# A change to a kernel

A Trainium2 kernel in raw Bass. Each change is traced through the code before it is run; then its result is given, and at the end why.

## The inputs

From the reference program:

~~~python
kernel_name = 'mk_flamingo_gated_d2_seqx_r8_9a86ac'
~~~

The reference program's inputs, by name, type and shape:

~~~text
x: float32 [4, 256, 256]
ctx_512: float32 [4, 256, 64]
g_xattn: float32 [2]
g_ffn: float32 [2]
L0_xattn_W0: float32 [8, 64, 32]
L0_xattn_a_self0: float32 [8, 32]
L0_xattn_a_neigh0: float32 [8, 32]
L0_xattn_b0: float32 [8, 32]
L0_xattn_W1: float32 [8, 256, 32]
L0_xattn_a_self1: float32 [8, 32]
L0_xattn_a_neigh1: float32 [8, 32]
L0_xattn_b1: float32 [8, 32]
L0_ffn_gate_w: float32 [704, 256]
L0_ffn_up_w: float32 [704, 256]
L0_ffn_down_w: float32 [256, 704]
L0_ffn_gate_s: float32 [704]
L0_ffn_up_s: float32 [704]
L0_ffn_down_s: float32 [256]
L1_xattn_Wq: float32 [64, 64]
L1_xattn_Wk: float32 [64, 64]
L1_xattn_gamma_raw: float32 []
L1_ffn_gate_w: float32 [8, 256]
L1_ffn_w1: float32 [8, 512, 256]
L1_ffn_w2: float32 [8, 256, 512]
L1_ffn_w3: float32 [8, 512, 256]
~~~

## The kernel

This version passes the check below. Parts that the changes do not touch are left out, as marked.

~~~python
from contextlib import ExitStack
import concourse.bass as bass
from concourse import mybir
F32, I32, U32, BF16 = mybir.dt.float32, mybir.dt.int32, mybir.dt.uint32, mybir.dt.bfloat16
ALU = mybir.AluOpType
ACT = mybir.ActivationFunctionType
AX = mybir.AxisListType
P = 128
B, N, C = 4, 256, 256
T = B * N // P
D = 64
H, FO = 8, 32
WX = H * FO + 2 * H
INTER = 704
IT = -(-INTER // P)
FULL = INTER // P
TAIL = INTER - FULL * P
# ... lines 18 to 39 left out
def rows(ap):
    n = 1
    for s in ap.shape:
        n *= s
    flat = ap if len(ap.shape) == 1 else ap.rearrange("a b -> (a b)")
    return flat.rearrange("(a n) -> a n", a=1).to_broadcast([P, n])
def build(nc, x_in, ctxT_in, g_xattn, g_ffn, gamma, w0_in, w0T_in, b0_in, w1_in, w1T_in, a_in, b1_in,
          gw_in, uw_in, dw_in, gs_in, us_in, ds_in, wq_in, wk_in, rg_in, e1_in, e3_in, e2_in,
          out, force_general=False):
    xn3_dram = nc.dram_tensor("xn3_rows", [B * N, C], F32, kind="Internal").ap()
    f_dram = [nc.dram_tensor(f"graph_rows{b}", [N, C], F32, kind="Internal").ap() for b in range(B)]
    ctx = ExitStack()
    with ctx:
        def sb(name, shape, dt=F32):
            return ctx.enter_context(nc.sbuf_tensor(name, shape, dt))
        def sem(name):
            return ctx.enter_context(nc.semaphore(name))
        PS = ctx.enter_context(nc.psum_tensor("PS", [P, 8, 512], F32))
        ident = sb("ident", [P, P])
# ... lines 59 to 65 stand in the diff
        iota_c = sb("iota_c", [P, E])
        iota_w = sb("iota_w", [P, E])
        iota_b = sb("iota_b", [P, NL])
        iota_s = sb("iota_s", [P, SIDES * NO])
        token = sb("token", [P, 2, 2 * T])
        nhalf = sb("nhalf", [P, HT])
        node = sb("node", [P, 2])
        node16 = sb("node16", [P, 2], BF16)
        x = sb("x", [P, T, C])
        ctxT = sb("ctxT", [D, B * N])
        w0x = sb("w0x", [D, WX])
        w1x = sb("w1x", [P, 2, WX])
        b0 = sb("b0", [P, 2])
        b1 = sb("b1", [P, C])
        gates = sb("gates", [P, 5])
        tg = sb("tg", [P, 5])
        warm = sb("warm", [P, 1])
# ... lines 83 to 88 left out
        dw = e2[:, 5 * 1024:5 * 1024 + IT * C].rearrange("p (k n) -> p k n", k=IT)
        gs = sb("gs", [P, IT])
        us = sb("us", [P, IT])
        dsr = sb("dsr", [P, C])
        wq = sb("wq", [D, D])
        wk = sb("wk", [D, D])
# ... lines 95 to 97 left out
        hot = e1[:, 2 * 1024:3 * 1024].bitcast(BF16).rearrange("p (t c) -> p t c", t=T)
        hotT = e1[:, 3 * 1024:4 * 1024].bitcast(BF16).rearrange("p (b m c) -> p b m c", b=B, m=2)
        feat = e2[:, 2 * 1024:4 * 1024].rearrange("p (t c) -> p t c", t=T)
# ... lines 101 to 108 left out
        zb = sb("zb", [P, HT * C])
        zc = sb("zc", [P, HT * C])
        xn = sb("xn", [P, HT, C])
# ... lines 112 to 115 left out
        w0T = wbuf[:, 0, 0:2 * D].rearrange("p (k n) -> p k n", k=2)
        avec = wbuf[:, 0, 2 * D:2 * D + 4 * 2 * H].rearrange("p (l k n) -> p l k n", l=2, k=2)
        mix = wbuf[0:D, 0, 256:256 + D]
        w1T = wbuf[:, 1, :].rearrange("p (k n) -> p k n", k=2)
# ... lines 120 to 141 left out
        top = sb("top", [P, T, 8])
        lead = sb("lead", [P, T])
# ... lines 144 to 149 left out
        flag = sb("flag", [P, 3], I32)
        gctxT = sb("gctxT", [D, N])
# ... lines 152 to 158 left out
        gout = e1[:, 7 * 1024:7 * 1024 + 2 * C].rearrange("p (t c) -> p t c", t=2)
# ... lines 160 to 186 left out
        one8 = sb("one8", [P, E])
# ... lines 188 to 215 left out
        xgT = [hT[:, 5, q * C:(q + 1) * C].rearrange("p (k n) -> p k n", k=2) for q in range(2)]
        held1, held3 = [xnT[:, m].rearrange("p k n -> p (k n)") for m in range(2)]
        held2 = zb[:, :]
        x_loaded = [sem(f"x_loaded{h}") for h in range(2)]
        ctx_loaded = sem("ctx_loaded")
        w1_loaded = sem("w1_loaded")
        qk_loaded = sem("qk_loaded")
        gates_loaded = sem("gates_loaded")
# ... lines 224 to 228 left out
        consts = sem("consts")
        ones_ready = sem("ones_ready")
# ... lines 231 to 242 left out
        row_var_ready = sem("row_var_ready")
        row_dev_ready = sem("row_dev_ready")
        guess_ready = [sem(f"guess_ready{h}") for h in range(2)]
        row_counted = [sem(f"row_counted{h}") for h in range(2)]
        found_ready = sem("found_ready")
        lost_counted = sem("lost_counted")
        lost_ready = sem("lost_ready")
        full_search = [sem(f"full_search{h}") for h in range(2)]
        a2_ready = sem("a2_ready")
        a2T_done = sem("a2T_done")
        x3_ready = sem("x3_ready")
        attn_scales = sem("attn_scales")
# ... lines 255 to 260 stand in the diff
        hot_ready = sem("hot_ready")
        hotT_done = sem("hotT_done")
        hotT_copied = sem("hotT_copied")
        choice_done = sem("choice_done")
        choice_copied = sem("choice_copied")
        composed = sem("composed")
        index_ready = sem("index_ready")
        h0_done = sem("h0_done")
        h0_exp = sem("h0_exp")
        h0_ready = sem("h0_ready")
        feat_done = sem("feat_done")
        feat_exp = sem("feat_exp")
        token_ready = sem("token_ready")
# ... lines 274 to 316 left out
        w1_held = sem("w1_held")
        sides_ready = sem("sides_ready")
        ids_split = sem("ids_split")
        w3_held = sem("w3_held")
        w2_held = sem("w2_held")
        hhT_copied = sem("hhT_copied")
        y_done = sem("y_done")
        y_scaled = sem("y_scaled")
        sidx_set = sem("sidx_set")
        scattered = sem("scattered")
        CONSTS = 21
        HIDDEN_BANK = FEAT_BANK = (6, 4)
        SIM_BANK = (6, 7, 2, 3)
# ... lines 330 to 344 stand in the diff
                    ("ffn_up", 0, 4), ("ffn_up", 0, 5), ("turn_ffn", 2), ("turn_ffn", 3), ("ffn_up", 1, 0),
                    ("ffn_down", 0, 0), ("ffn_down", 0, 1), ("ffn_down", 1, 0), ("lost", 0), ("ffn_down", 1, 1), ("ffn_up", 1, 1),
                    ("kept", 0), ("ffn_up", 1, 2), ("ffn_up", 1, 3), ("ffn_up", 1, 4), ("turn_moe", 0), ("turn_moe", 1), ("ffn_up", 1, 5),
                    ("router", 0), ("router", 1), ("ffn_down", 2, 0), ("count", 0), ("ffn_down", 2, 1), ("list", 0),
                    ("ffn_down", 3, 0), ("ffn_down", 3, 1), ("lost", 1),
                    ("turn_x", 0), ("up1", 0), ("turn_x", 1), ("up3", 0),
                    ("up1", 1), ("kept", 1), ("turn_x", 2), ("up3", 1), ("down", 0),
                    ("up1", 2), ("turn_moe", 2), ("turn_x", 3), ("turn_moe", 3), ("up3", 2), ("router", 2), ("list", 1), ("router", 3), ("up1", 3), ("down", 1),
                    ("turn_x", 4), ("up3", 3), ("count", 1), ("down", 2),
# ... lines 354 to 362 stand in the diff
                     ("ffn_up", 1, 0), ("attn_scale", 0), ("ffn_up", 1, 1), ("attn_scale", 1), ("ffn_up", 1, 2),
                     ("norm_moe", 0), ("norm_moe", 1), ("ffn_up", 1, 3), ("ffn_up", 1, 4),
                     ("turn_moe", 0), ("turn_moe", 1), ("ffn_up", 1, 5), ("odds", 0),
                     ("copy_x", 0), ("attn_scale", 2), ("silu", 0), ("copy_x", 1), ("attn_scale", 3), ("silu", 1), ("copy_x", 2),
# ... lines 367 to 374 stand in the diff
                     ("ffn_up", 0, 1), ("index", 1), ("move", 1, 0), ("move", 1, 1),
                     ("ffn_up", 0, 2), ("add_graph", 1), ("norm_var", 1),
                     ("ffn_up", 0, 3), ("move", 2, 0), ("norm_ffn", 1),
                     ("ffn_up", 0, 4), ("move", 2, 1), ("ffn_up", 0, 5),
                     ("ffn_down", 0), ("attn_stats", 0), ("keep", 0), ("ffn_up", 1, 0), ("ffn_down", 1), ("attn_stats", 1),
                     ("attn_scale", 0), ("attn", 0), ("ffn_up", 1, 1), ("attn_scale", 1), ("attn_out", 0), ("moe_stats", 0),
                     ("attn_out", 1), ("moe_stats", 1), ("ffn_up", 1, 2), ("norm_moe", 0), ("norm_moe", 1), ("ffn_up", 1, 3),
                     ("ffn_up", 1, 4), ("ffn_up", 1, 5), ("choices", 0), ("choices", 1), ("onehots", 0), ("tokens", 0), ("ranks", 0),
                     ("ids", 0), ("odds", 0), ("ffn_down", 2),
                     ("attn_stats", 2), ("ffn_down", 3), ("attn_stats", 3), ("attn_scale", 2), ("keep", 1),
                     ("attn_scale", 3), ("gate", 0), ("attn", 1), ("attn_out", 2), ("moe_stats", 2),
                     ("attn_out", 3), ("moe_stats", 3), ("norm_moe", 2), ("spare", 0), ("norm_moe", 3), ("shares", 0), ("gate", 1),
                     ("choices", 2), ("coefs", 0), ("choices", 3), ("gate", 2),
# ... lines 388 to 398 left out
        LN = order(DVE_ORDER, ("norm_var", "attn_stats", "moe_stats"))
        XT = order(PE_ORDER, ("turn_ffn", "turn_moe"))
        HEAD_STEPS = 12
        PRE_STEPS, MID_STEPS, POST_STEPS = 8, 7, 6
        BATCH_STEPS = PRE_STEPS + MID_STEPS + POST_STEPS + 2 * H * HEAD_STEPS
# ... lines 404 to 411 left out
            return 1, j - E
        def expert_of(j):
            return EARLY[j] if j < E else LATE[j - E]
        def kept_in(j):
            return j % E if j < STATIC else 1
        block = ctx.enter_context(nc.Block())
        @block.sync
        def _(sp):
            xv = x_in.rearrange("(t p) c -> p t c", p=P)
            sp.dma_start(ctxT[:, :], ctxT_in).then_inc(ctx_loaded, 16)
            sp.dma_start(w0x[:, 0:H * FO], w0_in).then_inc(ctx_loaded, 16)
            sp.dma_start(x[:, 0:HT, :], xv[:, 0:HT, :]).then_inc(x_loaded[0], 16)
# ... lines 424 to 430 stand in the diff
                sp.dma_start(v[:, :], src).then_inc(ffn_loaded, 16)
            def load_expert(e):
                load_weights(e, ((e1, e1_in), (e3, e3_in), (e2, e2_in)))
            def load_weights(e, pieces):
                for w, src in pieces:
                    sp.dma_start(w[:, e * 1024:(e + 1) * 1024], src[e]).then_inc(experts_loaded[e], 16)
            def load_down():
                sp.dma_start(dw[:, 0:FULL, :], dw_in[0:FULL * P, :].rearrange("(k p) n -> p k n", p=P))\
                  .then_inc(ffn_loaded, 16)
                sp.dma_start(dw[P - TAIL:P, FULL, :], dw_in[FULL * P:INTER, :]).then_inc(ffn_loaded, 16)
                sp.dma_start(dsr[:, :], rows(ds_in)).then_inc(ffn_loaded, 16)
            for b in range(B):
                if b == 2:
                    load_down()
                sp.wait_ge(token_ready, b + 1)
                sp.dma_start(f_dram[b].rearrange("(t p) c -> p t c", p=P),
                             feat[:, 2 * b:2 * b + 2, :]).then_inc(feat_stored[b], 16)
            sp.dma_start(rg[:, :, :], rg_in.rearrange("(k p) n -> p k n", p=P)).then_inc(router_loaded, 16)
            sp.wait_ge(graph_over, HT)
            for e in range(2):
                load_expert(e)
            sp.wait_ge(graph_over, T)
            for e in (2, 3, 4, 7):
                load_expert(e)
            for p, (t, n) in enumerate(PARTS):
                if p == 2:
                    sp.wait_ge(ffn_u_done, 2 * FULL)
                    sp.wait_ge(ffn_g_done, 2 * IT)
                    for e in (5, 6):
                        load_weights(e, ((e1, e1_in), (e3, e3_in)))
                    sp.wait_ge(down_done, len(PARTS))
                    for e in (5, 6):
                        load_weights(e, ((e2, e2_in),))
                sp.wait_ge(x3_ready, p + 1)
                sp.dma_start(out.rearrange("(t p) c -> p t c", p=P)[:, t:t + n, :],
                             xr[:, t:t + n, :]).then_inc(out_stored[p], 16)
                sp.wait_ge(xn_ready, XT["turn_moe", p] + 1)
                sp.dma_start(xn3_dram.rearrange("(t p) c -> p t c", p=P)[:, t:t + n, :],
                             xn[:, t % HT:t % HT + n, :]).then_inc(rows_stored[p], 16)
            for p in range(len(PARTS)):
                sp.wait_ge(out_stored[p], 16)
                sp.wait_ge(rows_stored[p], 16)
        @block.gpsimd
        def _(pool):
            done = [0]
            def own(ins):
                done[0] += 1
                ins.then_inc(pool_done, 1)
                pool.wait_ge(pool_done, done[0])
            pool.memset(ones[:, :], 1.0).then_inc(ones_ready, 1)
            pool.memset(nhalf[:, :], -0.5).then_inc(consts, 1)
            pool.memset(one8[:, :], 1.0).then_inc(consts, 1)
            own(pool.memset(ident[:, :], 0.0))
            pool.affine_select(out=ident[:, :], in_=ident[:, :], compare_op=ALU.not_equal, fill=1.0,
                               base=0, pattern=[[-1, P]], channel_multiplier=1).then_inc(consts, 1)
# ... lines 486 to 493 stand in the diff
            own(pool.iota(iota_s[:, :], [[1, SIDES * NO]], base=1 - SIDES, channel_multiplier=0, **small))
            pool.iota(iota_q[:, :], [[FEW, QUEUES]], base=P, channel_multiplier=0, **small).then_inc(consts, 1)
            own(pool.iota(iota_w[:, :], [[-P, E]], base=E * P, channel_multiplier=0, **small))
            pool.memset(iota_w[:, 0:1], 0.0).then_inc(consts, 1)
            own(pool.iota(iota_c[:, :], [[P, E]], base=-P, channel_multiplier=0, **small))
            pool.memset(iota_c[:, 0:1], float((E - 1) * P)).then_inc(consts, 1)
            pool.iota(iota_b[:, :], [[1, NL]], base=0, channel_multiplier=0, **small).then_inc(consts, 1)
            pool.memset(Os[:, :, :, 0:HT - 1], 0.0).then_inc(consts, 1)
            for h in range(2):
                pool.iota(token[:, 0, h * 2 * HT:(h + 1) * 2 * HT], [[0, 2], [P, HT]], base=h * HT * P - PAD,
                          channel_multiplier=0, **small).then_inc(consts, 1)
            pool.iota(token[:, 1, :], [[0, 2 * T]], base=0, channel_multiplier=1, **small).then_inc(consts, 1)
            pool.memset(dw[0:P - TAIL, FULL, :], 0.0).then_inc(consts, 1)
            pool.memset(hT[0:P - TAIL, FULL, :], 0.0).then_inc(consts, 1)
            pool.wait_ge(consts, 3)
            pool.tensor_copy(ident16[:, :], ident[:, :]).then_inc(consts, 1)
            pool.memset(half_power[:, :], 0.5).then_inc(consts, 1)
            pool.memset(norms[:, :], 0.0).then_inc(consts, 1)
# ... lines 512 to 517 stand in the diff
            for n in range(SIDES):
                own(pool.memset(side_pad[n * FEW:(n + 1) * FEW, n:n + 1], 0.0))
                ins = own(pool.memset(side_pad[(1 - n) * FEW:(2 - n) * FEW, n:n + 1], float(PAD)))
            pool.sem_inc(sides_ready)
            def deviations(name, i):
                n = LN[name, i]
                first, tiles = PARTS[i] if name in ("attn_stats", "moe_stats") else (i * HT, HT)
                pool.wait_ge(var_ready, n + 1)
                pool.tensor_tensor(rstd[:, first:first + tiles], veps[:, first:first + tiles],
                                   nhalf[:, 0:tiles], ALU.pow).then_inc(rstd_ready, 1)
            def spread(h):
                cols = slice(h * HT, (h + 1) * HT)
                pool.wait_ge(row_var_ready, h + 1)
                pool.tensor_tensor(row_dev[:, cols], row_mv[:, cols, 1], half_power[:, cols], ALU.pow)\
                    .then_inc(row_dev_ready, 1)
            def gather_rows(b):
                pool.wait_ge(index_ready, b // 2 + 1)
                pool.wait_ge(feat_stored[b], 16)
                for t in range(2 * b, 2 * b + 2):
                    pool.sem_inc(pool_passed)
# ... lines 538 to 544 left out
            def gather(j):
# ... lines 546 to 553 left out
                pool.sem_inc(pool_passed)
# ... lines 555 to 558 left out
            def scatter(j):
# ... lines 560 to 569 left out
                pool.sem_inc(pool_passed)
# ... lines 571 to 574 left out
            def gather_over(v, q):
                pool.tensor_copy(gidx[q][:, :], ids[1][:, bass.ds(v + E, 1)]).then_inc(gidx_set, 1)
                pool.wait_ge(gidx_set, v + 1)
                pool.sem_inc(pool_passed)
# ... lines 579 to 582 left out
            def scatter_over(v, q):
# ... lines 584 to 587 left out
                for n in range(SIDES):
                    pool.wait_ge(scattered, v * 32 + 16 * (STATIC + 1 + n))
                    pool.sem_inc(pool_passed)
# ... lines 591 to 620 left out
                    pool.wait_ge(xgT_done, v + (STATIC + 3))
                    pool.wait_ge(gathered[1 - q], i * 16 + 16 * (3 + q))
                    gather_over(v + 3, 1 - q)
                    scatter_over(v, q)
            pool.wait_ge(scattered, pairs * 64 + 16 * (STATIC + 1))
            for q in range(2):
                pool.wait_ge(gathered[q], pairs * 16 + 16 * (4 - q))
        @block.scalar
        def _(act):
            copy = ACT.Copy
            act.dma_start(wq[:, :], wq_in).then_inc(qk_loaded, 16)
            act.dma_start(wk[:, :], wk_in).then_inc(qk_loaded, 16)
            act.dma_start(b0[:, :], b0_in).then_inc(b0_loaded, 16)
# ... lines 634 to 644 stand in the diff
            def queries(h):
                for q in range(2):
                    act.wait_ge(qk_done, q + 2)
                    act.activation(th[0:D, q, :], PS[0:D, 2 + q, :], copy).then_inc(qk_copied, 1)
            def sims(h):
                for q in range(2 * h, 2 * h + 2):
                    act.wait_ge(sim_done, q + 1)
                    act.activation(sim[:, 2 * q:2 * q + 2, :],
                                   PS[:, SIM_BANK[q], :].rearrange("p (a n) -> p a n", a=2),
# ... lines 654 to 660 stand in the diff
                act.activation(work[:, 0, 2 * H:6 * H], w1a, ACT.Square, accum_out=norms[:, 3:4]).then_inc(wa_copied, 1)
            def sum_x(h):
                act.wait_ge(x_loaded[h], 16)
                act.activation(half(a2, h), half(x, h), ACT.Square, accum_out=squares[:, h:h + 1])\
                    .then_inc(x_squared, 1)
            def sum_ctx(h):
                act.activation(hT[0:D, 0:2, :].rearrange("p k n -> p (k n)"), ctxT[:, :], ACT.Square,
                               accum_out=norms[0:D, 0:1])
            def sum_hidden(h):
                act.wait_ge(h0_ready, 2 * h + 2)
                col = (1, 4)[h]
                act.activation(xnT[:, h, :, :], h0T[:, :, h * HN:(h + 1) * HN], ACT.Square, accum_out=norms[:, col:col + 1])\
                   .then_inc(norms_ready, 1)
# ... lines 674 to 686 left out
            def graph_hot(h):
                for b in range(2):
                    act.wait_ge(hotT_done, 2 * h + b + 1)
                    act.activation(hotT[:, 2 * h + b, :, :], PS[:, HOT_BANK[h] + b, :].rearrange("p (m n) -> p m n", m=2),
                                   copy).then_inc(hotT_copied, 1)
            def choice(h):
                act.wait_ge(choice_done, h + 1)
                act.activation(chosen[:, h * HT:(h + 1) * HT], PS[:, HOT_BANK[h], 0:HT], copy).then_inc(choice_copied, 1)
            def hidden(h):
                if h == 0:
                    act.wait_ge(b0_loaded, 16)
                for k in range(2):
                    act.wait_ge(h0_done, 2 * h + k + 1)
                    act.activation(z[h][:, k * HN:(k + 1) * HN], PS[:, HIDDEN_BANK[h] + k, :], ACT.Exp,
                                   bias=b0[:, k:k + 1]).then_inc(h0_exp, 1)
            def graph_feat(h, p):
                act.wait_ge(feat_done, 2 * h + p + 1)
                act.activation(z[h][:, p * HN:(p + 1) * HN], PS[:, FEAT_BANK[h] + p, :], ACT.Exp).then_inc(feat_exp, 1)
            def gates_in(h):
                act.wait_ge(gates_loaded, 48)
                act.activation(tg[:, 0:4], gates[:, 0:4], ACT.Tanh)
                act.activation(tg[:, 4:5], gates[:, 4:5], ACT.Tanh, scale=0.5).then_inc(gates_tanh, 1)
            def general_path():
                with act.Fori(0, B) as b:
# ... lines 711 to 713 left out
                    for at in (PRE_STEPS, PRE_STEPS + H * HEAD_STEPS + MID_STEPS):
                        with act.Fori(0, H) as hd:
                            act.wait_ge(general, start + hd * HEAD_STEPS + (at + 6))
                            act.activation(gEa[:, 0, :], gEb[:, 0, :], ACT.Exp, bias=gnm[:, 0:1],
                                           accum_out=gsum[:, 0:1])
                            act.activation(gEa[:, 1, :], gEb[:, 1, :], ACT.Exp, bias=gnm[:, 1:2],
                                           accum_out=gsum[:, 1:2]).then_inc(general, 1)
                        act.wait_ge(general, start + (at + H * HEAD_STEPS + 2))
                        act.activation(gEb[:, :, :], gEa[:, :, :], ACT.Exp).then_inc(general, 1)
                act.wait_ge(general, 1 + B * BATCH_STEPS)
            def graph_check(h):
                act.wait_ge(flag_ready, 1)
                r = act.value_load(flag[0:1, 0:1], min_val=0, max_val=1)
# ... lines 727 to 740 left out
            def ffn_up(h, it):
                n = h * IT + it
                if n == 0:
                    act.wait_ge(scales_ready, 1)
                    act.activation(warm[:, :], tg[:, 0:1], ACT.Silu)
# ... lines 746 to 748 left out
                M, to = (P, 0) if it < FULL else (TAIL, P - TAIL)
                act.activation(th[to:to + M, n % 2, :], PS[0:M, n % 2, :], ACT.Silu,
# ... lines 751 to 769 left out
            def odds(h):
                act.wait_ge(d_ready, h + 1)
                act.activation(Ek[:, h, :, :, :].rearrange("p k t e -> p (k t e)"),
                               Dk[:, h, :, :, :].rearrange("p k t e -> p (k t e)"), ACT.Exp, scale=-1.0)\
                   .then_inc(ek_ready, 1)
                act.activation(warm[:, :], tg[:, 0:1], ACT.Silu)
# ... lines 776 to 793 left out
            def scale_y(j):
# ... lines 795 to 800 left out
                act.activation(yv[kept_in(j)], PS[:, Y_BANK, (j % 2) * C:(j % 2 + 1) * C], copy,
                               scale=coef[h][:, at:at + 1]).then_inc(y_scaled, 1)
            def scale_y_over(j, q):
                act.wait_ge(y_done, j + 1)
                act.activation(yv[q], PS[:, Y_BANK, q * C:(q + 1) * C], copy, scale=coef[1][:, bass.ds(j - E, 1)])\
                   .then_inc(y_scaled, 1)
            steps = dict(mix=mix_in, queries=queries, sims=sims, count=count, weights=weights, sigmoids=sigmoids,
                         sum_x=sum_x, sum_ctx=sum_ctx, sum_hidden=sum_hidden, hot=graph_hot, choice=choice,
                         hidden=hidden, feat=graph_feat, attn_scale=attn_scale, norm_moe=norm_moe, odds=odds, copy_x=copy_x, silu=silu, scale_y=scale_y,
                         gates=gates_in, graph_check=graph_check, turn_ffn=turn_ffn, ffn_up=ffn_up, turn_moe=turn_moe)
            for name, *at in ACT_ORDER:
# ... lines 812 to 833 left out
        def _(dve):
            done = [0]
            def own(ins):
                done[0] += 1
                ins.then_inc(dve_done, 1)
                dve.wait_ge(dve_done, done[0])
# ... lines 840 to 870 left out
            def guess_rows(h):
                cols = slice(h * HT, (h + 1) * HT)
                dve.wait_ge(row_dev_ready, h + 1)
                own(dve.scalar_tensor_tensor(out=guess[:, cols], in0=row_dev[:, cols], scalar=-GUESS,
                                             in1=row_mv[:, cols, 0], op0=ALU.mult, op1=ALU.subtract))
                dve.tensor_copy(bar[:, 0, cols], guess[:, cols]).then_inc(guess_ready[h], 1)
            def move(n, h):
# ... lines 878 to 882 left out
                own(dve.tensor_tensor(guess[:, cols], guess[:, cols], step[:, cols], ALU.subtract))
# ... lines 884 to 959 left out
            def keep(h):
                search(STEPS, h)
                dve.wait_ge(lost_counted, h + 1)
                dve.tensor_scalar(flag[:, 1 + h:2 + h], PS[:, 6, 0:1], 1.0, None, ALU.min).then_inc(lost_ready, 1)
                dve.wait_ge(lost_ready, h + 1)
                with dve.If(dve.value_load(flag[0:1, 1 + h:2 + h], min_val=0, max_val=1)):
# ... lines 966 to 970 left out
            def top_rows(h):
                dve.wait_ge(x_loaded[h], 16)
                for t in range(h * HT, (h + 1) * HT):
                    n = mark(dve.max(out=top[:, t, :], in_=x[:, t, :]))
                after(n)
            def hot_rows(h):
                for t in range(h * HT, (h + 1) * HT):
                    dve.tensor_scalar(hot[:, t, :], x[:, t, :], top[:, t, 0:1], None, ALU.is_ge)\
                       .then_inc(hot_ready, 1)
            def lead_check(h):
                own(dve.tensor_tensor(lead[:, :], top[:, :, 0], top[:, :, 1], ALU.subtract))
                dve.wait_ge(x_squared, 2)
                dve.tensor_scalar(far[:, :], squares[:, :], APART / C, APART * EPS, ALU.mult, ALU.add)
                own(dve.tensor_tensor(lead[:, :], lead[:, :], lead[:, :], ALU.mult))
                own(dve.tensor_tensor(apart[:, :].rearrange("p (a t) -> p a t", a=2),
                                      lead[:, :].rearrange("p (a t) -> p a t", a=2),
# ... lines 987 to 990 left out
            def graph_flag(h):
# ... lines 992 to 997 left out
                own(dve.scalar_tensor_tensor(out=sums[:, 6:7], in0=sums[:, 5:6], scalar=1.0, in1=sums[:, 7:8],
                                             op0=ALU.add, op1=ALU.subtract))
                dve.tensor_scalar(flag[:, 0:1], sums[:, 6:7], 1.0, None, ALU.min).then_inc(flag_ready, 1)
            def scale_down(h):
# ... lines 1002 to 1004 left out
                dve.tensor_tensor(dw[:, :, :], dw[:, :, :], dsr[:, :].unsqueeze(1).to_broadcast([P, IT, C]),
                                  ALU.mult).then_inc(dw_scaled, 1)
            def scales(h):
# ... lines 1008 to 1013 left out
            def hidden_elu(h):
                for k in range(2):
                    zk = z[h][:, k * HN:(k + 1) * HN]
                    dve.wait_ge(h0_exp, 2 * h + k + 1)
                    own(dve.tensor_scalar(zk, zk, 1.0, 1.0, ALU.min, ALU.subtract))
# ... lines 1019 to 1021 left out
            def feat_elu(h, p):
# ... lines 1023 to 1025 left out
                own(dve.tensor_scalar(zp, zp, 1.0, 1.0, ALU.min, ALU.subtract))
                dve.tensor_tensor(feat[:, t:t + 2, :].rearrange("p t c -> p (t c)"), PS[:, FEAT_BANK[h] + p, :], zp,
                                  ALU.max).then_inc(token_ready, 1)
            def index(h):
# ... lines 1030 to 1045 left out
            def general_path():
                g = general
                dve.memset(gnm[:, :], 0.0).then_inc(g, 1)
                def heads(start, at, b):
                    with dve.Fori(0, H) as hd:
                        k = start + hd * HEAD_STEPS + at
                        dve.wait_ge(g, k)
                        for m in range(2):
                            ins = dve.tensor_scalar(gD[:, m, :], ident[:, :],
                                                    gfeat[:, m, bass.ds(hd + (H * FO + H), 1)], None, ALU.mult)
                        ins.then_inc(g, 1)
                        dve.wait_ge(g, k + 2)
                        for m in range(2):
                            ins = dve.tensor_scalar(gEa[:, m, :], PS[:, 6, 0:N],
                                                    gfeat[:, m, bass.ds(hd + H * FO, 1)], None, ALU.add)
# ... lines 1061 to 1081 left out
                with dve.Fori(0, B) as b:
# ... lines 1083 to 1085 left out
                    for m in range(2):
                        ins = dve.bn_stats(gstat[:, m, :], flat[:, bass.ds(b * (2 * C) + m * C, C)])
# ... lines 1088 to 1099 left out
                    for m in range(2):
                        ins = dve.tensor_scalar(mask[:, m, :], flat[:, bass.ds(b * (2 * C) + m * C, C)], gmv[:, m, 0:1],
                                                grstd[:, m:m + 1], ALU.subtract, ALU.mult)
                    ins.then_inc(g, 1)
                    dve.wait_ge(g, start + 7)
                    dve.tensor_scalar(mask[:, :, :], mask[:, :, :], 1.0, BIG, ALU.subtract, ALU.mult).then_inc(g, 1)
                    heads(start, PRE_STEPS, b)
                    k = start + (PRE_STEPS + H * HEAD_STEPS)
# ... lines 1108 to 1122 left out
                    heads(start, PRE_STEPS + H * HEAD_STEPS + MID_STEPS, b)
                    k = start + (PRE_STEPS + 2 * H * HEAD_STEPS + MID_STEPS)
                    dve.wait_ge(g, k)
                    dve.tensor_tensor(gout[:, :, :], gout[:, :, :], b1[:, :].unsqueeze(1).to_broadcast([P, 2, C]),
# ... lines 1127 to 1134 left out
                    xb = flat[:, bass.ds(b * (2 * C), 2 * C)]
# ... lines 1136 to 1140 left out
            def graph_check(h):
                dve.wait_ge(flag_ready, 1)
                r = dve.value_load(flag[0:1, 0:1], min_val=0, max_val=1)
                with dve.If(r):
                    general_path()
            def normalise(t, tiles):
                for i in range(t, t + tiles):
                    ins = dve.tensor_scalar(xn[:, i % HT, :], xr[:, i, :], mv[:, i, 0:1], rstd[:, i:i + 1],
                                            ALU.subtract, ALU.mult)
# ... lines 1150 to 1184 left out
            def attn_scale(p):
                t, n = PARTS[p]
                deviations(LN["attn_stats", p])
                cols, to = slice(t, t + n), slice(t, t + n)
                own(dve.tensor_scalar(rs[:, 0, to], rstd[:, cols], cc[:, 2:3], None, ALU.mult))
                dve.scalar_tensor_tensor(out=rs[:, 1, to], in0=mv[:, cols, 0], scalar=-1.0, in1=rs[:, 0, to],
                                         op0=ALU.mult, op1=ALU.mult)
                own(dve.tensor_scalar(rs[:, 2, to], rs[:, 0, to], 1.0, None, ALU.add))
                dve.sem_inc(attn_scales)
            def attn_out(p):
# ... lines 1195 to 1197 left out
                dve.scalar_tensor_tensor(out=xp, in0=z[t // HT][:, (t % HT) * C:(t % HT + n) * C],
# ... lines 1199 to 1235 left out
            def odds(h):
                cols = slice(h * HT, (h + 1) * HT)
                for k in range(2):
                    ins = dve.tensor_tensor(Dk[:, h, k], mx8[:, cols, k].unsqueeze(2).to_broadcast([P, HT, E]), sc[:, cols, :],
                                            ALU.subtract)
                own(ins)
                dve.tensor_scalar(flat(Dk, h), flat(Dk, h), 0.0, None, ALU.max).then_inc(d_ready, 1)
            def shares(h):
# ... lines 1244 to 1261 left out
                own(dve.tensor_tensor(rest[:, h], mk[:, h], parts[:, h, 0], ALU.subtract))
                own(dve.tensor_copy(parts[:, h, 1], rest[:, h]))
                own(dve.tensor_tensor(parts[:, h, 2], rest[:, h], parts[:, h, 1], ALU.subtract))
# ... lines 1265 to 1287 left out
            def places(to, at, n):
                for m in range(0, n, 4):
                    dve.tensor_tensor(to[:, m:m + 4, :], iota_p[:, :].unsqueeze(1).to_broadcast([P, 4, P]),
# ... lines 1291 to 1303 left out
            def spare_slots(h):
                own(dve.tensor_scalar(cap[:, :], tally[:, 0, :, HT], float(P), None, ALU.min))
                dve.tensor_tensor(spare[:, :], tally[:, 0, :, HT], cap[:, :], ALU.subtract)
                own(dve.tensor_tensor(slot[:, 0], tally[:, 0, :, 0:HT], cap[:, :].unsqueeze(2).to_broadcast([P, E, HT]),
                                      ALU.subtract))
# ... lines 1309 to 1311 left out
            def ranks_late():
# ... lines 1313 to 1319 left out
                own(dve.tensor_tensor_scan(incl[:, :], one8[:, :], nblk[:, :], 0.0, ALU.mult, ALU.add))
                own(dve.tensor_tensor(base[:, :], incl[:, :], nblk[:, :], ALU.subtract))
# ... lines 1322 to 1377 left out
            steps = dict(onehots=onehots, odds=odds, shares=shares, tokens=tokens, ranks=ranks, spare=spare_slots, ids=take_ids,
                         coefs=coefs, experts=experts, gate=gate, top=top_rows, hot=hot_rows, lead=lead_check, flag=graph_flag, add_graph=add_graph, spread=spread, guess=guess_rows,
                         move=move, keep=keep, attn_scale=attn_scale, attn_out=attn_out, scales=scales, index=index, scale_down=scale_down,
                         hidden_elu=hidden_elu, feat_elu=feat_elu, graph_check=graph_check, norm_var=norm_var,
                         norm_ffn=norm_ffn, ffn_up=ffn_up, ffn_down=ffn_down, attn_stats=attn_stats, attn=attn, moe_stats=moe_stats, norm_moe=norm_moe,
                         choices=choices)
            for stage in DVE_ORDER:
# ... lines 1385 to 1392 left out
            def hold(to, w, at, ready):
                dve.tensor_copy(to, w[:, bass.ds(at, 1024)]).then_inc(ready, 1)
# ... lines 1395 to 1410 left out
                    hold(held1, e1, ahead, w1_held)
                    dve.wait_ge(y_done, j - 1)
                    gate_block(j, q)
                    hold(held3, e3, ahead, w3_held)
                    dve.wait_ge(y_done, j)
                    hold(held2, e2, here, w2_held)
        @block.tensor
        def _(pe):
            def open_clock_gate(n, bank):
                for _ in range(n):
                    pe.matmul(PS[:, bank, 0:P], ones[:, :], ones[:, :], start=True, stop=True)
            def stay_warm(n, bank):
# ... lines 1423 to 1428 stand in the diff
                for q in range(2):
                    pe.matmul(PS[0:D, 2 + q, :], mix, ctxT[:, q * 512:(q + 1) * 512],
                              start=True, stop=True).then_inc(qk_done, 1)
            def sims(h):
                pe.wait_ge(qk_copied, 3)
                pe.wait_ge(token_ready, 2)
                for t in range(h * HT, (h + 1) * HT):
                    b = t // 2
                    mm = pe.matmul(PS[:, SIM_BANK[b], (t % 2) * N:(t % 2 + 1) * N],
                                   th[0:D, t // HT, (t % HT) * P:(t % HT + 1) * P],
                                   ctxT[:, b * N:(b + 1) * N], start=True, stop=True)
                    if t % 2:
# ... lines 1441 to 1452 stand in the diff
                if h == 0:
                    pe.wait_ge(ctx_loaded, 16 * 2)
                for k in range(2):
                    pe.matmul(PS[:, HIDDEN_BANK[h] + k, :], w0x[:, k * P:(k + 1) * P], ctxT[:, h * HN:(h + 1) * HN],
                              start=True, stop=True).then_inc(h0_done, 1)
            def graph_feat(h, p):
# ... lines 1459 to 1468 stand in the diff
            def graph_hot(h):
                for b in range(2):
                    pe.wait_ge(hot_ready, HT * h + 2 * b + 2)
                    for m in range(2):
                        for n in range(2):
                            mm = pe.matmul(PS[:, HOT_BANK[h] + b, m * 256 + n * P:m * 256 + (n + 1) * P],
                                           hot[:, h * HT + 2 * b + n, m * P:(m + 1) * P], ident16[:, :],
                                           start=True, stop=True)
                    mm.then_inc(hotT_done, 1)
            def choice(h):
                pe.wait_ge(hotT_copied, 2 * h + 2)
                for i in range(HT):
# ... lines 1481 to 1484 left out
            def compose(h):
# ... lines 1486 to 1492 left out
            def general_path():
                g = general
                def heads(start, at):
                    with pe.Fori(0, H) as hd:
                        k = start + hd * HEAD_STEPS + at
                        pe.wait_ge(g, k + 1)
                        for m in range(2):
                            mm = pe.matmul(PS[:, 6, m * P:(m + 1) * P], ones[:, :], gD[:, m, :], start=True, stop=True)
# ... lines 1501 to 1513 left out
                with pe.Fori(0, B) as b:
# ... lines 1515 to 1521 left out
                    k = start + (PRE_STEPS + H * HEAD_STEPS)
# ... lines 1523 to 1534 left out
                    heads(start, PRE_STEPS + H * HEAD_STEPS + MID_STEPS)
                pe.wait_ge(g, 1 + B * BATCH_STEPS)
            def graph_flag(h):
                pe.wait_ge(norms_ready, 2)
                pe.wait_ge(wa_copied, 1)
                pe.wait_ge(lead_ready, 1)
                pe.wait_ge(token_ready, 2)
                pe.matmul(PS[:, FLAG_BANK, FLAG_AT:FLAG_AT + 6], ones[:, :], norms[:, :], start=True, stop=True)\
                  .then_inc(bad_counted, 1)
            def graph_check(h):
                pe.wait_ge(flag_ready, 1)
                r = pe.value_load(flag[0:1, 0:1], min_val=0, max_val=1)
                with pe.If(r):
                    general_path()
            def turn_ffn(q):
# ... lines 1550 to 1558 left out
                if q == 1:
                    pe.wait_ge(ffn_loaded, 16 * 7)
                    pe.wait_ge(wa_copied, 1)
# ... lines 1562 to 1587 left out
            def lost(h):
# ... lines 1589 to 1592 left out
                pe.matmul(PS[:, 6, 0:1], ones[:, :], found[:, 1, 2 * h + 1:2 * h + 2], start=True, stop=True)\
# ... lines 1594 to 1623 left out
            def count(h):
# ... lines 1625 to 1629 left out
                to = PS[:, COUNT_BANK[h], 0:E * (HT + 1)].rearrange("p (e t) -> p e t", e=E)
                for s in range(HT):
                    mm = pe.matmul(to[:, :, 0:HT], before[:, :] if s == 0 else ones[:, :], Os[:, h, :, HT - 1 - s:2 * HT - 1 - s],
                                   start=(s == 0), stop=(s == HT - 1))
                for t in range(HT):
                    mm = pe.matmul(to[:, :, HT], ones[:, :], Os[:, h, :, HT - 1 + t], start=(t == 0), stop=(t == HT - 1))
# ... lines 1636 to 1684 left out
            def down(j):
# ... lines 1686 to 1691 left out
                for f in range(F // P):
                    mm = pe.matmul(PS[:, Y_BANK, q * C:(q + 1) * C], hh[q][:, f * P:(f + 1) * P],
                                   W2[expert_of(j)][:, f * C:(f + 1) * C], start=(f == 0), stop=(f == F // P - 1))
# ... lines 1695 to 1714 left out
            def down_over(o, q, at):
# ... lines 1716 to 1718 left out
                for k in range(4):
                    for n in range(SIDES):
                        mm = pe.matmul(PS[side(n), Y_BANK, q * C:(q + 1) * C], hhT[q][:, k * P + n * FEW:k * P + (n + 1) * FEW],
                                       held2[:, k * C:(k + 1) * C] if n else e2[:, bass.ds(at + k * C, C)],
                                       start=(k == 0), stop=(k == 3))
                mm.then_inc(y_done, 1)
            steps = dict(count=count, list=block_list, turn_x=turn_x, up1=up1, up3=up3, down=down, mix=mix_weights, queries=queries, sims=sims, weights=weights, hidden=hidden, feat=graph_feat,
                         hot=graph_hot, choice=choice, compose=compose, stay_warm=stay_warm,
                         flag=graph_flag, graph_check=graph_check, turn_ffn=turn_ffn, ffn_up=ffn_up, ffn_down=ffn_down, lost=lost, kept=kept,
                         turn_moe=turn_moe, router=router)
            pe.wait_ge(ones_ready, 1)
            open_clock_gate(WARM_UP, 7)
            pe.wait_ge(consts, CONSTS)
            for name, *at in PE_ORDER:
# ... lines 1733 to 1768 left out
def kernel(**inputs):
# ... lines 1770 to 1778 left out
    def by_head(layer):
        a = np.zeros((H, FO, 2, H), i["L0_xattn_a_self0"].dtype)
        for n, name in enumerate(("self", "neigh")):
            for h in range(H):
                a[h, :, n, h] = i[f"L0_xattn_a_{name}{layer}"][h]
        return a.reshape(H * FO, 2 * H)
# ... lines 1785 to 1787 left out
    arrays = {
        "x_in": i["x"].reshape(B * N, C),
        "ctxT_in": i["ctx_512"].reshape(B * N, D).T,
        "g_xattn": i["g_xattn"], "g_ffn": i["g_ffn"], "gamma": i["L1_xattn_gamma_raw"].reshape(1),
        "w0_in": i["L0_xattn_W0"].transpose(1, 0, 2).reshape(D, H * FO),
        "w0T_in": i["L0_xattn_W0"].transpose(0, 2, 1).reshape(H * FO, D),
        "b0_in": i["L0_xattn_b0"].reshape(2, P).T,
        "w1_in": i["L0_xattn_W1"].transpose(1, 0, 2).reshape(C, H * FO),
        "w1T_in": i["L0_xattn_W1"].transpose(0, 2, 1).reshape(H * FO, C),
# ... lines 1797 to 1808 left out
    args.append(nc.dram_tensor(_OUT, [B * N, C], F32, kind="ExternalOutput").ap())
    build(nc, *args)
    r = run(nc, [arrays], core_ids=[0])
    return r.results[0][_OUT].reshape(B, N, C)
~~~

## The check

Each version is built for the chip and then run in the instruction-level simulator with its race detector on. The run must end, and the outputs must be finite and agree with the reference within bounds. A version can fail by a data race, a semaphore race, a deadlock, NaN or inf, wrong values, a read of memory that it has not written, or a refusal by the build. The simulator fills memory that was never written with NaN and refuses most reads of bytes that still belong to an earlier tile. The race detector takes semaphore waits and drains, with what follows from them, as order. Queue order serves between TensorE's matmuls and transposes, except in the row-tile case below; on another engine it does not order a compute instruction's write after an earlier compute instruction's read, whatever the distance. It also counts as data races, when nothing orders them, two engines on one PSUM bank and 32-partition quadrant, reads included; two matmuls from different row tiles of one tiling mode into one bank and quadrant; and two Pool instructions in which different Q7 cores both read or both write the same 16 partitions, the cores being counted from each operand's start partition. A wait on an engine's compute instruction covers its earlier compute instructions. Most reads of SBUF or PSUM bytes last written under another tensor's name are refused, padding included.

## Change 1, to the kernel above

~~~diff
--- before.py
+++ after.py
@@ -59,7 +59,9 @@
         ident16 = sb("ident16", [P, P], BF16)
         ones = sb("ones", [P, P])
         before = sb("before", [P, P])
-        first_row = sb("first_row", [P, P])
+        bias_rows = sb("bias_rows", [P, P], BF16)
+        bias_parts = sb("bias_parts", [P, C], BF16)
+        bias_rest = sb("bias_rest", [P, C])
         iota_p = sb("iota_p", [P, P])
         iota_e = sb("iota_e", [P, E])
         iota_q = sb("iota_q", [P, QUEUES])
@@ -255,6 +257,7 @@
         x2_scaled = sem("x2_scaled")
         norm_scales = sem("norm_scales")
         wa_done = sem("wa_done")
+        bias_ready = sem("bias_ready")
         wa_copied = sem("wa_copied")
         scales_ready = sem("scales_ready")
         dw_scaled = sem("dw_scaled")
@@ -330,15 +333,15 @@
         FLAG_BANK, FLAG_AT = 7, 0
         FFN_TURN_BANK = 6
         HOT_BANK = (0, 6)
-        WARM_UP = 14
+        WARM_UP = 10
         PARTS = tuple((t, 2) for t in range(0, T, 2))
         TURN_BANK = (6, 7, 5, 7)
         KEPT_BANK = 6
         COUNT_BANK = (0, 5)
         LIST_AT = ((2, 0), (6, C), (7, 0), (5, 0))
         Y_BANK = 6
-        PE_ORDER = [("hidden", 0), ("hidden", 1), ("stay_warm", 5, 3), ("feat", 0, 0), ("hot", 0), ("feat", 0, 1), ("choice", 0),
-                    ("mix", 0), ("stay_warm", 3, 3), ("compose", 0), ("feat", 1, 0), ("weights", 0), ("flag", 0), ("feat", 1, 1),
+        PE_ORDER = [("hidden", 0), ("hidden", 1), ("weights", 0), ("stay_warm", 1, 3), ("feat", 0, 0), ("hot", 0), ("feat", 0, 1), ("choice", 0),
+                    ("mix", 0), ("stay_warm", 3, 3), ("compose", 0), ("feat", 1, 0), ("flag", 0), ("feat", 1, 1),
                     ("queries", 0), ("stay_warm", 6, 6), ("graph_check", 0), ("sims", 0), ("sims", 1),
                     ("turn_ffn", 0), ("turn_ffn", 1),
                     ("ffn_up", 0, 0), ("hot", 1), ("ffn_up", 0, 1), ("choice", 1), ("compose", 1), ("ffn_up", 0, 2), ("ffn_up", 0, 3),
@@ -354,9 +357,9 @@
                     ("up1", 4), ("turn_x", 5), ("up3", 4), ("down", 3),
                     ("up1", 5), ("turn_x", 6), ("up3", 5), ("list", 2), ("down", 4),
                     ("up1", 6), ("turn_x", 7), ("up3", 6), ("down", 5)]
-        ACT_ORDER = [("hidden", 0), ("sum_x", 0), ("hidden", 1), ("sum_ctx", 0), ("sum_hidden", 0), ("feat", 0, 0), ("hot", 0),
+        ACT_ORDER = [("hidden", 0), ("sum_x", 0), ("hidden", 1), ("sum_ctx", 0), ("sum_hidden", 0), ("weights", 0), ("feat", 0, 0), ("hot", 0),
                      ("gates", 0), ("sum_x", 1), ("feat", 0, 1), ("choice", 0), ("mix", 0), ("sum_hidden", 1), ("feat", 1, 0),
-                     ("weights", 0), ("feat", 1, 1), ("queries", 0), ("graph_check", 0), ("sims", 0), ("sims", 1),
+                     ("feat", 1, 1), ("queries", 0), ("graph_check", 0), ("sims", 0), ("sims", 1),
                      ("turn_ffn", 0), ("turn_ffn", 1), ("ffn_up", 0, 0), ("hot", 1), ("count", 0, 0), ("ffn_up", 0, 1), ("choice", 1),
                      ("count", 0, 1), ("ffn_up", 0, 2), ("count", 1, 0), ("ffn_up", 0, 3), ("count", 1, 1), ("ffn_up", 0, 4),
                      ("sigmoids", 0), ("ffn_up", 0, 5), ("turn_ffn", 2), ("turn_ffn", 3), ("sigmoids", 1),
@@ -367,8 +370,8 @@
                      ("norm_moe", 2), ("norm_moe", 3), ("turn_moe", 2), ("silu", 2), ("copy_x", 3), ("turn_moe", 3), ("scale_y", 0),
                      ("silu", 3), ("scale_y", 1), ("copy_x", 4), ("scale_y", 2), ("silu", 4), ("odds", 1), ("copy_x", 5), ("scale_y", 3),
                      ("silu", 5), ("copy_x", 6), ("scale_y", 4), ("silu", 6), ("copy_x", 7), ("scale_y", 5)]
-        DVE_ORDER = [("hidden_elu", 0), ("top", 0), ("hot", 0), ("feat_elu", 0, 0), ("hidden_elu", 1), ("feat_elu", 0, 1), ("index", 0),
-                     ("top", 1), ("lead", 0), ("scales", 0), ("flag", 0), ("graph_check", 0),
+        DVE_ORDER = [("hidden_elu", 0), ("top", 0), ("hot", 0), ("top", 1), ("feat_elu", 0, 0), ("hidden_elu", 1), ("feat_elu", 0, 1), ("index", 0),
+                     ("lead", 0), ("scales", 0), ("flag", 0), ("graph_check", 0),
                      ("add_graph", 0), ("norm_var", 0), ("feat_elu", 1, 0),
                      ("norm_ffn", 0), ("feat_elu", 1, 1), ("hot", 1), ("spread", 0), ("spread", 1), ("guess", 0),
                      ("ffn_up", 0, 0), ("guess", 1), ("scale_down", 0),
@@ -424,7 +427,9 @@
             sp.dma_start(w1x[:, :, 0:H * FO], w1_in.rearrange("(k p) n -> p k n", p=P)).then_inc(w1_loaded, 16)
             sp.dma_start(b1[:, :], rows(b1_in)).then_inc(w1_loaded, 16)
             sp.dma_start(x[:, HT:T, :], xv[:, HT:T, :]).then_inc(x_loaded[1], 16)
-            sp.wait_ge(x_loaded[1], 16)
+            sp.dma_start(gates[:, 0:2], rows(g_xattn)).then_inc(gates_loaded, 16)
+            sp.dma_start(gates[:, 2:4], rows(g_ffn)).then_inc(gates_loaded, 16)
+            sp.dma_start(gates[:, 4:5], rows(gamma)).then_inc(gates_loaded, 16)
             for w, src in ((gw, gw_in), (uw, uw_in)):
                 sp.dma_start(w[:, :, :], src.rearrange("(k p) n -> p k n", p=P)).then_inc(ffn_loaded, 16)
             for v, src in ((gs, gs_in), (us, us_in)):
@@ -486,8 +491,10 @@
             own(pool.memset(before[:, :], 1.0))
             pool.affine_select(out=before[:, :], in_=before[:, :], compare_op=ALU.is_gt, fill=0.0,
                                base=0, pattern=[[1, P]], channel_multiplier=-1).then_inc(consts, 1)
-            own(pool.memset(first_row[:, :], 0.0))
-            pool.memset(first_row[0:1, :], 1.0).then_inc(consts, 1)
+            own(pool.memset(bias_rows[:, :], 0.0))
+            for n in range(3):
+                own(pool.memset(bias_rows[32 * n:32 * n + 1, :], 1.0))
+            pool.sem_inc(consts)
             small = dict(allow_small_or_imprecise_dtypes=True)
             pool.iota(iota_p[:, :], [[1, P]], base=0, channel_multiplier=0, **small).then_inc(consts, 1)
             pool.iota(iota_e[:, :], [[1, E]], base=0, channel_multiplier=0, **small).then_inc(consts, 1)
@@ -512,6 +519,13 @@
             own(pool.iota(node[:, :], [[P, 2]], base=0, channel_multiplier=1, **small))
             pool.tensor_copy(node16[:, :], node[:, :]).then_inc(consts, 1)
             pool.wait_ge(consts, CONSTS)
+            pool.wait_ge(w1_loaded, 16 * 2)
+            own(pool.tensor_copy(bias_parts[:, :], b1[:, :]))
+            own(pool.tensor_tensor(bias_rest[:, :], b1[:, :], bias_parts[:, :], ALU.subtract))
+            own(pool.tensor_copy(bias_parts[32:64, :], bias_rest[32:64, :]))
+            own(pool.tensor_copy(bias_parts[64:P, :], bias_rest[64:P, :]))
+            own(pool.tensor_tensor(bias_rest[64:P, :], bias_rest[64:P, :], bias_parts[64:P, :], ALU.subtract))
+            pool.tensor_copy(bias_parts[64:P, :], bias_rest[64:P, :]).then_inc(bias_ready, 1)
             bound = pool.to_reg(B * N - 1)
             half_bound = pool.to_reg(HN - 1)
             last_node = pool.to_reg(N - 1)
@@ -634,11 +648,9 @@
             act.dma_start(w1T, w1T_in.rearrange("(k p) n -> p k n", p=P)).then_inc(logits_loaded, 16)
             act.dma_start(avec, a_in.rearrange("l (k p) n -> p l k n", p=P)).then_inc(logits_loaded, 16)
             act.dma_start(w0T, w0T_in.rearrange("(k p) n -> p k n", p=P)).then_inc(logits_loaded, 16)
-            act.dma_start(gates[:, 0:2], rows(g_xattn)).then_inc(gates_loaded, 16)
-            act.dma_start(gates[:, 2:4], rows(g_ffn)).then_inc(gates_loaded, 16)
-            act.dma_start(gates[:, 4:5], rows(gamma)).then_inc(gates_loaded, 16)
+            act.wait_ge(ones_ready, 1)
+            act.activation(warm[:, :], ones[:, 0:1], ACT.Exp)
             act.wait_ge(consts, CONSTS)
-            act.activation(warm[:, :], one8[:, 0:1], ACT.Exp)
             def mix_in(h):
                 act.wait_ge(qk_done, 1)
                 act.activation(mix, PS[0:D, 2, 0:D], copy).then_inc(qk_copied, 1)
@@ -654,7 +666,7 @@
                                    copy, scale=1.0 / 16.0).then_inc(sim_copied, 1)
             def weights(h):
                 act.wait_ge(wa_done, 1)
-                w0a, w1a = PS[0:D, 1, 0:2 * H], PS[:, 1, 2 * H:6 * H]
+                w0a, w1a = PS[0:D, 2, 0:2 * H], PS[:, 2, 2 * H:6 * H]
                 act.activation(w0x[:, H * FO:WX], w0a, copy)
                 act.activation(w1x[:, :, H * FO:WX], w1a.rearrange("p (k n) -> p k n", k=2), copy)
                 act.activation(work[0:D, 0, 0:2 * H], w0a, ACT.Square, accum_out=norms[0:D, 2:3])
@@ -1423,6 +1435,7 @@
                 open_clock_gate(n, bank)
             def mix_weights(h):
                 pe.wait_ge(qk_loaded, 32)
+                pe.wait_ge(wa_copied, 1)
                 pe.matmul(PS[0:D, 2, 0:D], wq[:, :], wk[:, :], start=True, stop=True).then_inc(qk_done, 1)
             def queries(h):
                 pe.wait_ge(qk_copied, 1)
@@ -1441,12 +1454,11 @@
                         mm.then_inc(sim_done, 1)
             def weights(h):
                 pe.wait_ge(logits_loaded, 48)
-                pe.wait_ge(hotT_copied, 2)
                 for k in range(2):
-                    pe.matmul(PS[0:D, 1, 0:2 * H], w0T[:, k, :], avec[:, 0, k, :], start=(k == 0), stop=(k == 1))
+                    pe.matmul(PS[0:D, 2, 0:2 * H], w0T[:, k, :], avec[:, 0, k, :], start=(k == 0), stop=(k == 1))
                 for f in range(2):
                     for k in range(2):
-                        mm = pe.matmul(PS[:, 1, (f + 1) * 2 * H:(f + 2) * 2 * H], w1T[:, k, f * P:(f + 1) * P],
+                        mm = pe.matmul(PS[:, 2, (f + 1) * 2 * H:(f + 2) * 2 * H], w1T[:, k, f * P:(f + 1) * P],
                                        avec[:, 1, k, :], start=(k == 0), stop=(k == 1))
                 mm.then_inc(wa_done, 1)
             def hidden(h):
@@ -1459,10 +1471,11 @@
                 pe.wait_ge(h0_ready, 2 * h + 2)
                 if h == 0 and p == 0:
                     pe.wait_ge(w1_loaded, 16 * 2)
+                    pe.wait_ge(bias_ready, 1)
                 for i in range(2):
                     t = h * HT + 2 * p + i
                     to = PS[:, FEAT_BANK[h] + p, i * C:(i + 1) * C]
-                    pe.matmul(to, first_row[:, :], b1[:, :], start=True, stop=False)
+                    pe.matmul(to, bias_rows[:, :], bias_parts[:, :], start=True, stop=False)
                     for k in range(2):
                         mm = pe.matmul(to, h0T[:, k, t * P:(t + 1) * P], w1x[:, k, 0:C], start=False, stop=(k == 1))
                 mm.then_inc(feat_done, 1)
~~~

### Trace

1. The hunks, in order.
- Buffers: `first_row` (512 B per partition) goes. `bias_rows` [128,128] BF16 (256 B), `bias_parts` [128,256] BF16 (512 B) and `bias_rest` [128,256] F32 (1024 B) come.
- New semaphore `bias_ready`.
- `WARM_UP` 14 to 10. PE order: `weights` moves to third place, and the first `stay_warm` drops from 5 to 1 (bank 3).
- ACT order: `weights` moves ahead of `("feat", 0, 0)`. DVE order: `("top", 1)` moves ahead of `("feat_elu", 0, 0)`.
- SP: the wait on `x_loaded[1]` goes; three `gates` DMAs come from ACT.
- Pool: `bias_rows` memsets, `pool.sem_inc(consts)`, and six bias instructions.
- ACT: the warm-up Exp reads `ones` after `ones_ready`. `weights` reads PSUM bank 2 instead of 1.
- PE: `mix_weights` gains `wait_ge(wa_copied, 1)`; `weights` uses bank 2 and loses `wait_ge(hotT_copied, 2)`; `graph_feat` waits `bias_ready` and uses the new bias operands.

2. Space grows by 256 + 512 + 1024 - 512 = 1280 B per partition. Many allocations are left out, so the total cannot be formed.

3. Does `consts` still reach exactly 21? The printed increments are nhalf 1, one8 2, ident 3, before 4, bias_rows 5 (`pool.sem_inc(consts)`), iota_p 6, iota_e 7, iota_q 8, iota_w 9, iota_c 10, iota_b 11, Os 12, token 13, 14 and 15, dw 16, hT 17, ident16 18, half_power 19, norms 20, node16 21. The count agrees with `CONSTS = 21`.

4. Can the sequencer's `sem_inc` run ahead of the memsets? Each of the four memsets is inside `own`, which ends with `pool.wait_ge(pool_done, done[0])`. When `sem_inc` runs, all of them have completed, and so have the earlier `consts` increments on Pool. The first three increments, which `pool.wait_ge(consts, 3)` needs, all come before it. No wait can be met by a different increment.

5. Is `bias_rows` correct and free of Pool core races? The full memset of 0.0 uses cores by their own partitions. The trips n = 0, 1, 2 then write rows 0, 32 and 64, each counted from core 0. Row 32 was written by core 2 before and row 64 by core 4, but a wait stands between each pair. Rows 0, 32 and 64 hold 1.0, the rest 0.

6. Bias chain on Pool. `pool.wait_ge(w1_loaded, 16 * 2)` is the full count of the two DMAs `w1x` and `b1` printed for that semaphore, so `b1` has landed on all 128 partitions.
- Instruction 1: parts = bf16(b1), all rows.
- Instruction 2: rest = b1 - parts, all rows.
- Instruction 3: parts[32:64] = bf16(rest).
- Instruction 4: parts[64:128] = bf16(rest).
- Instruction 5: rest[64:128] -= parts[64:128].
- Instruction 6: parts[64:128] = bf16(rest), with `bias_ready`.

Row 0 holds the high part, row 32 the middle and row 64 the low. Instructions 3 and 4 start at partitions 32 and 64, so their cores differ from those of 1 and 2; each is preceded by an `own` wait. Instruction 6 has no `own` after it, but the following Pool work (`to_reg`, `side_pad`) does not name these tensors, and the first `side_pad` memset writes only partitions 0 to 63, which instruction 6 does not touch, and has an `own` wait of its own. All operands are in SBUF, and casts from F32 to BF16 on Pool already occur in `ident16`. No accumulation into a BF16 output happens.

7. Value of the bias matmul: bias_rows.T @ bias_parts gives, for every output row, high + middle + low. The other 125 rows multiply finite numbers by 0. Three 8-bit significands cover the F32 significand closely. Both operands are BF16, K is 128, N is 256 and the output is F32 in half a bank. The next matmuls with `start=False` accumulate F32 products into the same columns. The flags are unchanged from `start=True, stop=False`, and the two groups i = 0, 1 run one after the other, so the bank-wide clearing of the written bits that the Trainium skill's PSUM page describes reaches no open group.

8. Who orders those operand reads? PE waits `consts, CONSTS` before its order list, covering `bias_rows`; `pe.wait_ge(bias_ready, 1)` in the first `graph_feat` covers `bias_parts`, and later feats follow it on the same queue. Closed.

9. Bank 2 at the new place of `weights`. Before it PE has written bank 7 (warm-up), banks 6 and 7 (`hidden` 0) and 4 and 5 (`hidden` 1). Nothing has touched bank 2. The first group writes columns 0:16 on 64 partitions, closed at k = 1; the second 16:32; the third 32:48. A later `start=True` clears bits but not data, and each earlier group is complete. `wa_done` is on the last matmul, and matmuls complete in program order.

10. While ACT reads bank 2 for four activations, can PE write it? Next on PE are `stay_warm` (bank 3), feat (bank 6), hot (banks 0 and 1), feat (bank 7), choice (bank 0), then mix into bank 2. Mix has `pe.wait_ge(wa_copied, 1)`, raised by the last of the four activations. That wait covers the earlier ACT reads, so the bank conflict is closed. `queries` comes later, behind `qk_copied`.

11. Does anything lean on the removed `hotT_copied` wait? It protected bank 1, which `weights` no longer writes. `choice` has its own `pe.wait_ge(hotT_copied, 2 * h + 2)`. The body of `compose` is left out, but it still follows `choice` and mix.

12. Side effects of moving ACT `weights`. It writes `w0x[:, 256:272]` and `w1x[:, :, 256:272]`; PE's `hidden` reads `w0x` up to 255 and its `graph_feat` reads `w1x` 0:C, so for these two the columns are disjoint. It writes `norms` columns 2 and 3 after ACT's `consts` wait, so the memset is done. It writes `work`, whose definition is left out; no printed earlier user conflicts.

13. Deadlock? PE `weights` waits `logits_loaded` 48, from ACT DMAs issued with no wait printed before them. ACT reaches `weights` after `sum_hidden` 0, which needs `h0_ready` 2 from DVE `hidden_elu` 0, the first DVE step. That needs only `hidden` 0 on PE and ACT. Mix then gets `wa_copied`. Feat gets `bias_ready` from Pool, which depends only on DMAs and its own constants. DVE `top` 1 waits only `x_loaded[1]`, from an SP DMA with no wait in front. No cycle.

14. The removed SP wait saw only a DMA of `x`, so it ordered no compute engine. `top` and `sum_x` wait on `x_loaded` themselves, what follows comes behind them, and the next SP DMAs write `gates`, weights and scales. `gates_in` keeps the full 48 from the three moved DMAs, to the same columns.

15. The ACT warm-up Exp: `ones` is set by `pool.memset(ones[:, :], 1.0).then_inc(ones_ready, 1)`, and ACT waits it first. All 128 rows are written.

16. DVE `top` 1 writes tiles 4 to 7 of `top`, while `hot` 0 reads tiles 0 to 3. `after(n)` stands before later readers; `lead` still follows both.

17. Weighing: no fault was found. The riskiest new access is the reuse of bank 2 by `weights` ahead of `mix`, closed by `pe.wait_ge(wa_copied, 1)`; next are the Pool part copies with shifted cores, closed by `own`. What remains open is unseen space and the aliasing of `work`. The forecast is a pass.

Verdict before the run: it passes the check (chance of passing: 86 in 100).

### Result

The version passed the check.

## Why change 1 passed

A near version failed with a data race:

~~~text
PsumBankConflict: PSUM bank conflict (core 0): Activation READ(PS) and the earlier PE WRITE(PS) both use PSUM bank 5, partitions 0-31, and nothing orders them: the earlier instruction is PE instruction #16 and engine Activation is only synchronized with PE instructions through #14.
Prior Instruction I-2365 :  PE Matmult out=[dt.float32@PS_set+2560:[[4096, 64], [1, 16]]] in=[dt.float32@wbuf_set+144:[[1024, 128], [1, 16]], dt.float32@wbuf_set+64:[[1024, 128], [1, 64]]] start_tensor_calc=False stop_tensor_calc=True tile_size=(128, 64) tile_position=(0, 0) 
[cut]
~~~

From that version to this one:

~~~diff
--- before.py
+++ after.py
@@ -667,5 +667,5 @@
             def weights(h):
                 act.wait_ge(wa_done, 1)
-                w0a, w1a = PS[0:D, 5, 0:2 * H], PS[:, 5, 2 * H:6 * H]
+                w0a, w1a = PS[0:D, 2, 0:2 * H], PS[:, 2, 2 * H:6 * H]
                 act.activation(w0x[:, H * FO:WX], w0a, copy)
                 act.activation(w1x[:, :, H * FO:WX], w1a.rearrange("p (k n) -> p k n", k=2), copy)
@@ -1436,4 +1436,5 @@
             def mix_weights(h):
                 pe.wait_ge(qk_loaded, 32)
+                pe.wait_ge(wa_copied, 1)
                 pe.matmul(PS[0:D, 2, 0:D], wq[:, :], wk[:, :], start=True, stop=True).then_inc(qk_done, 1)
             def queries(h):
@@ -1455,8 +1456,8 @@
                 pe.wait_ge(logits_loaded, 48)
                 for k in range(2):
-                    pe.matmul(PS[0:D, 5, 0:2 * H], w0T[:, k, :], avec[:, 0, k, :], start=(k == 0), stop=(k == 1))
+                    pe.matmul(PS[0:D, 2, 0:2 * H], w0T[:, k, :], avec[:, 0, k, :], start=(k == 0), stop=(k == 1))
                 for f in range(2):
                     for k in range(2):
-                        mm = pe.matmul(PS[:, 5, (f + 1) * 2 * H:(f + 2) * 2 * H], w1T[:, k, f * P:(f + 1) * P],
+                        mm = pe.matmul(PS[:, 2, (f + 1) * 2 * H:(f + 2) * 2 * H], w1T[:, k, f * P:(f + 1) * P],
                                        avec[:, 1, k, :], start=(k == 0), stop=(k == 1))
                 mm.then_inc(wa_done, 1)
~~~

The risk is the early place of `weights`: right after `("hidden", 1)`, whose matmuls fill `HIDDEN_BANK[1] + k`, banks 4 and 5. ACT's `hidden` then reads bank 5 through `act.wait_ge(h0_done, 2 * h + k + 1)`, value 4, which orders it only after the hidden matmul.

The near version put `weights` in bank 5. Ten warm-up matmuls and four hidden ones make 14; the message's #16 is the second `weights` matmul, and its offset 2560 = 5 × 512 matches. The Activation read is not named; likely the Exp of `hidden` 1. The deciding rule, stated by the check and by the PSUM page of the Trainium skill, is that two engines may not be unordered on one bank and quadrant.

Here `PS[0:D, 2, 0:2 * H]` and its companions use bank 2, which no earlier PE step touches. The original kernel used bank 1 at a later place, behind `pe.wait_ge(hotT_copied, 2)`.

Bank 2 is next written by `mix_weights`, and `pe.wait_ge(wa_copied, 1)` holds that until ACT's last `weights` read. By the printed orders `choice` already waits on `hotT_copied`, which ACT raises after `weights`, so that order exists twice; a version with bank 2 but without the new wait is not shown.

On a chip. No chip run of this version is shown, and a pass in the simulator leaves that open.

The trace in hindsight. The forecast was right. Steps 9 and 10 decided it: step 9 places `hidden` 1 in banks 4 and 5 and finds bank 2 untouched, and step 10 orders the later `mix` write.

The counts of 21 increments, 1280 B and 125 zero rows recompute.

Steps 2, 11, 12 and 16 rested partly on left-out lines: the space total, the body of `compose`, the definition of `work`, the body of `after`. The pass settles the space doubt and, for the simulator only, the aliasing doubt.

To carry over. When a matmul group moves earlier in the PE order, list which banks the steps just before it filled and whether another engine's reads of those banks are waited for; then check who next writes the bank it moved to.
